# Reordered key and value projection jobs in the attention pass, with a retimed prologue and context schedule and merged normalise instructions on GpSimd

A Trainium2 kernel in raw Bass, reviewed for correctness before it was run.

## The reference

~~~python
import numpy as np
import jax
import jax.numpy as jnp
def _softmax(x, axis=-1):
    return jax.nn.softmax(x, axis=axis)
def _gelu(x):
    return jax.nn.gelu(x, approximate=True)
def _silu(x):
    return jax.nn.silu(x)
def _sigmoid(x):
    return jax.nn.sigmoid(x)
def _layernorm(x, axis=-1, eps=1e-05):
    m = jnp.mean(x, axis=axis, keepdims=True)
    v = jnp.var(x, axis=axis, keepdims=True)
    return (x - m) / jnp.sqrt(v + eps)
def _scatter_add(tgt, idx, src, axis=0):
    return tgt.at[idx].add(src)
def _segment_sum(src, seg, n):
    return jax.ops.segment_sum(src, seg, n)
kernel_name = 'mk_xattn_ffn_d1_seqx_r4_2b3bef'
def setup_inputs(seed: int=0):
    np.random.seed(seed)
    _w = jnp.asarray
    def _rec_inputs():
        import jax
        import jax.numpy as jnp
        _rk = jax.random.key(seed)
        x = -0.0003929 + 0.9999 * jax.random.normal(jax.random.fold_in(_rk, 1), (8, 512, 512), jnp.float32)
        _lenS = 512 - jax.random.randint(jax.random.fold_in(_rk, 7), (8,), 0, max(1, 512 // 4) + 1, jnp.int32)
        _lenS2 = 1601 - jax.random.randint(jax.random.fold_in(_rk, 8), (8,), 0, max(1, 1601 // 4) + 1, jnp.int32)
        _ctx_2048P = jax.random.normal(jax.random.fold_in(_rk, 11), (8, 16, 512), jnp.float32)
        _ctx_2048c = jax.random.dirichlet(jax.random.fold_in(_rk, 511), 0.3 * jnp.ones((16,), jnp.float32), (8, 1601))
        _ctx_2048t = jnp.einsum('bsk,bkd->bsd', _ctx_2048c, _ctx_2048P)
        _ctx_2048t = _ctx_2048t * jax.lax.rsqrt(jnp.mean(jnp.square(_ctx_2048t)) + 1e-12) * 0.953939
        ctx_2048 = -0.000514642 + 1.00011 * (_ctx_2048t + 0.3 * jax.random.normal(jax.random.fold_in(_rk, 611), (8, 1601, 512), jnp.float32))
        return (x, ctx_2048)
    x, ctx_2048 = _rec_inputs()
    def _L0_xattn_setup():
        import jax, jax.numpy as jnp
        import numpy as np
        NUM_HEADS = 16
        def _qdq(x):
            s = jnp.maximum(jnp.max(jnp.abs(x), axis=-1, keepdims=True) / 127.0, 1e-08)
            return jnp.clip(jnp.round(x / s), -127.0, 127.0) * s
        key = jax.random.key(seed)
        ks = jax.random.split(key, 8)
        B, N, M, D = (2, 1024, 128, 512)
        w_std = 0.02
        return {'x': jax.random.normal(ks[0], (B, N, D), jnp.float32), 'cond': jax.random.normal(ks[1], (B, M, D), jnp.float32), 'wq': jax.random.normal(ks[2], (D, D), jnp.float32) * w_std, 'bq': jax.random.normal(ks[3], (D,), jnp.float32) * w_std, 'wkv': jax.random.normal(ks[4], (2 * D, D), jnp.float32) * w_std, 'bkv': jax.random.normal(ks[5], (2 * D,), jnp.float32) * w_std, 'wp': jax.random.normal(ks[6], (D, D), jnp.float32) * w_std, 'bp': jax.random.normal(ks[7], (D,), jnp.float32) * w_std}
    _L0_xattn_all = _L0_xattn_setup()
    _L0_xattn_in = {k: v for k, v in _L0_xattn_all.items() if k in ('wq', 'bq', 'wkv', 'bkv', 'wp', 'bp')}
    del _L0_xattn_all
    def _L0_ffn_setup():
        import jax, jax.numpy as jnp
        import numpy as np
        B, S, D = (4, 512, 512)
        E, K, M = (8, 2, 256)
        key = jax.random.key(seed)
        k0, k1, k2, k3, k4 = jax.random.split(key, 5)
        d_scale = D ** (-0.5)
        m_scale = M ** (-0.5)
        return {'x': jax.random.normal(k0, (B, S, D), jnp.float32), 'w_gate': jax.random.normal(k1, (D, E), jnp.float32) * d_scale, 'wi_0': jax.random.normal(k2, (E, D, M), jnp.float32) * d_scale, 'wi_1': jax.random.normal(k3, (E, D, M), jnp.float32) * d_scale, 'wo': jax.random.normal(k4, (E, M, D), jnp.float32) * m_scale}
    _L0_ffn_all = _L0_ffn_setup()
    _L0_ffn_in = {k: v for k, v in _L0_ffn_all.items() if k in ('w_gate', 'wi_0', 'wi_1', 'wo')}
    del _L0_ffn_all
    return {'x': x, 'ctx_2048': ctx_2048, 'L0_xattn_wq': _L0_xattn_in['wq'], 'L0_xattn_bq': _L0_xattn_in['bq'], 'L0_xattn_wkv': _L0_xattn_in['wkv'], 'L0_xattn_bkv': _L0_xattn_in['bkv'], 'L0_xattn_wp': _L0_xattn_in['wp'], 'L0_xattn_bp': _L0_xattn_in['bp'], 'L0_ffn_w_gate': _L0_ffn_in['w_gate'], 'L0_ffn_wi_0': _L0_ffn_in['wi_0'], 'L0_ffn_wi_1': _L0_ffn_in['wi_1'], 'L0_ffn_wo': _L0_ffn_in['wo']}
def reference(x, ctx_2048, L0_xattn_wq, L0_xattn_bq, L0_xattn_wkv, L0_xattn_bkv, L0_xattn_wp, L0_xattn_bp, L0_ffn_w_gate, L0_ffn_wi_0, L0_ffn_wi_1, L0_ffn_wo):
    import jax
    import jax.numpy as jnp
    def _L0_xattn_ref(x, cond, wq, bq, wkv, bkv, wp, bp):
        import jax, jax.numpy as jnp
        import numpy as np
        NUM_HEADS = 16
        def _qdq(x):
            s = jnp.maximum(jnp.max(jnp.abs(x), axis=-1, keepdims=True) / 127.0, 1e-08)
            return jnp.clip(jnp.round(x / s), -127.0, 127.0) * s
        B, N, C = x.shape
        M = cond.shape[1]
        H = NUM_HEADS
        Dh = C // H
        q = _qdq(x) @ _qdq(wq).T + bq
        kv = cond @ wkv.T + bkv
        k, v = jnp.split(kv, 2, axis=-1)
        q = q.reshape(B, N, H, Dh)
        k = k.reshape(B, M, H, Dh)
        v = v.reshape(B, M, H, Dh)
        scale = 1.0 / np.sqrt(Dh)
        attn = jax.nn.softmax(jnp.einsum('bnhd,bmhd->bhnm', q, k) * scale, axis=-1)
        o = jnp.einsum('bhnm,bmhd->bnhd', attn, v).reshape(B, N, C)
        out = _qdq(o) @ _qdq(wp).T + bp
        return out
    def _L0_ffn_ref(x, w_gate, wi_0, wi_1, wo):
        import jax, jax.numpy as jnp
        import numpy as np
        B, S, D = (4, 512, 512)
        E, K, M = (8, 2, 256)
        b, s, d = x.shape
        e = w_gate.shape[1]
        xf = x.reshape(-1, d)
        logits = jnp.dot(xf, w_gate)
        top_logits, top_idx = jax.lax.top_k(logits, K)
        weights = jax.nn.softmax(top_logits, axis=-1)
        flat_idx = top_idx.reshape(-1)
        sort_order = jnp.argsort(flat_idx)
        token_ids = sort_order // K
        sorted_x = jnp.take(xf, token_ids, axis=0)
        group_sizes = jnp.bincount(flat_idx, length=E).astype(jnp.int32)
        h0 = jax.lax.ragged_dot(sorted_x, wi_0, group_sizes)
        h1 = jax.lax.ragged_dot(sorted_x, wi_1, group_sizes)
        inter = jax.nn.silu(h0) * h1
        out_sorted = jax.lax.ragged_dot(inter, wo, group_sizes)
        unsort = jnp.argsort(sort_order)
        out = jnp.take(out_sorted, unsort, axis=0).reshape(-1, K, d)
        out = jnp.einsum('tkd,tk->td', out, weights)
        return out.reshape(b, s, d)
    x = x + _L0_xattn_ref(_layernorm(x, axis=-1), ctx_2048, L0_xattn_wq, L0_xattn_bq, L0_xattn_wkv, L0_xattn_bkv, L0_xattn_wp, L0_xattn_bp)
    x = x + _L0_ffn_ref(_layernorm(x, axis=-1), L0_ffn_w_gate, L0_ffn_wi_0, L0_ffn_wi_1, L0_ffn_wo)
    return x
_drawn_inputs = setup_inputs
def setup_inputs(seed=0):
    import zlib
    import numpy as np
    out = dict(_drawn_inputs(seed))
    spreads = {}
    factors = {'L0_xattn_bq': 38.053}
    for name, (base, spread) in spreads.items():
        noise = np.random.default_rng([zlib.crc32(name.encode()), seed]).standard_normal(out[name].shape)
        drawn = base * np.exp(spread * noise) if base else spread * noise
        out[name] = jnp.asarray(drawn.astype(out[name].dtype))
    for name, factor in factors.items():
        out[name] = (out[name] * factor).astype(out[name].dtype)
    return out
~~~

## The kernel before

This version passed the check below.

Parts that the change does not touch are left out, as marked.

~~~python
import itertools
from contextlib import ExitStack, contextmanager
import concourse.bass as bass
from concourse import mybir
F32 = mybir.dt.float32
F16 = mybir.dt.float16
BF16 = mybir.dt.bfloat16
I32 = mybir.dt.int32
U32 = mybir.dt.uint32
ALU = mybir.AluOpType
ACT = mybir.ActivationFunctionType
AX = mybir.AxisListType
P = 128
B, N, C = 8, 512, 512
M = 1601
H, DH = 16, 32
E, TOPK, FF = 8, 2, 256
CC = C // P
QT = N // P
HB = P // DH
NBLK = H // HB
KT = -(-M // P)
TAIL = M - (KT - 1) * P
VC = 2 * DH + 1
WSCALE = 64.0
EPS = 1e-5
ROUND = 12582912.0
QMAX = 127.0
@contextmanager
def phase(nc):
    with ExitStack() as held:
        sems = []
        def sem(name):
            sems.append(held.enter_context(nc.semaphore(name)))
# ... lines 35 to 47 left out
def sbuf(nc, held, name, shape, dt):
    return held.enter_context(nc.sbuf_tensor(name, shape, dt))
def banks(nc, held, names, dt=F32):
    n = 512 if dt == F32 else 1024
    return [held.enter_context(nc.psum_tensor(x, [P, n], dt)) for x in names]
# ... lines 53 to 131 left out
            for c in range(CC):
                sp.dma_start(raw[:, c, :], wkv_t[c * P:(c + 1) * P, :]).then_inc(loaded, 16)
        @block.vector
        def _(dve):
            dve.wait_ge(loaded, 16 * CC)
            for c in range(CC):
                dve.tensor_scalar(wkv[:, 0, c, :], raw[:, c, :], WSCALE, None, ALU.mult).then_inc(high, 1)
            for c in range(CC):
                dve.wait_ge(high, c + 1)
                dve.scalar_tensor_tensor(out=wkv[:, 1, c, :], in0=raw[:, c, :], scalar=WSCALE,
                                         in1=wkv[:, 0, c, :], op0=ALU.mult, op1=ALU.subtract)
def inverse_std(dve, done, var, std, rstd, tmp):
    done(dve.reciprocal(rstd, std))
    done(dve.tensor_tensor(tmp, rstd, rstd, ALU.mult))
    done(dve.scalar_tensor_tensor(out=tmp, in0=var, scalar=EPS, in1=tmp, op0=ALU.add, op1=ALU.mult))
    done(dve.tensor_scalar(tmp, tmp, -0.5, 1.5, ALU.mult, ALU.add))
    done(dve.tensor_tensor(rstd, rstd, tmp, ALU.mult))
ROUNDS = 4
TERMS = 3
GROUP = 2
GROUPS = -(-KT // GROUP)
SLOTS = HB * GROUPS
UNITS = B * NBLK
LAST = UNITS * SLOTS
LAG = 3
NP = 4
KEY_CUTS = [0, 512, 896, 1280, M]
RANGE_TILES = [range(KEY_CUTS[r] // P, -(-KEY_CUTS[r + 1] // P)) for r in range(4)]
STACK_CUTS = [0, KEY_CUTS[3], M]
LATE_GROUP = KEY_CUTS[3] // (GROUP * P)
NRAW = 4
BANKS = 3
SUM_LOW, SUM_HIGH = 0.5, float(2 ** 20)
OUT_HIGH = 1e30
TT = B * N // P
TILES = 72
assert TILES * P >= B * N * TOPK + E * (P - 1)
def group_tiles(g):
    return range(GROUP * g, min(GROUP * g + GROUP, KT))
def rows_of(kt):
    return P if kt < KT - 1 else TAIL
def steps_of(job):
    kind, _, r = job
    width = KEY_CUTS[r + 1] - KEY_CUTS[r] if kind == "k" else P
    return [width] * (TERMS * CC * (1 if kind == "k" else len(RANGE_TILES[r])))
OUT_SLOTS = dict(load=-6, bias=-2, round=0, ints=3, turn=6, stats=22)
OUT_SLOTS_END = dict(load=0, bias=4, round=0, ints=1, turn=2, stats=8)
NORM_SLOTS = dict(centre=0, high=1, low=2, xn_turn=7, xn_store=6)
NORM_SLOTS_END = dict(centre=0, high=1, low=2, xn_turn=3, xn_store=3)
QUANT_SLOTS = dict(q_round=0, q_ints=3, q_turn=6)
QUANT_SLOTS_FIRST = dict(q_round=0, q_ints=1, q_turn=2)
FOLLOWS = {
    "gate": dict(logits=1), "project": dict(y=1, x2=2, x2_store=8), "turn": dict(turned=1, project=4),
    "xn_turn": dict(xn_copy=1, gate=4), "q_turn": dict(q_turned=1), "q_project": dict(q_u=1, q_high=4, q_low=5, q_store=8),
}
FOLLOWS_END = {
    "gate": dict(logits=1), "project": dict(y=1, x2=2, x2_store=3), "turn": dict(turned=1, project=2),
    "xn_turn": dict(xn_copy=1, gate=2), "q_turn": dict(q_turned=1), "q_project": dict(q_u=1, q_high=2, q_low=3, q_store=5),
}
FIRST, END = -48, LAST + 48
class Plan:
    def __init__(self):
        self.table = {}
        for b in range(B):
            at = (NBLK * (b - 1)) * SLOTS if b else FIRST
            main = b > 0
            self.put("q_load", b, 0, at)
            self.put("q_aggregate", b, 0, at + (14 if main else 12))
            self.put("q_norm", b, 0, at + (15 if main else 12))
            self.put("q_scales", b, 0, at + (34 if main else 18))
            self.put("sx_store", b, 0, at + (36 if main else 18))
            self.put("sx_load", b, 0, at + (43 if main else 19))
            for m in range(QT):
                self.put("q_stats", b, m, at + (6 + 2 * m if main else 8 + m))
                self.put("q_centre", b, m, at + (24 + 2 * m if main else 13 + m))
                self.put("q_amax", b, m, at + (27 + 2 * m if main else 14 + m))
                for name, d in (QUANT_SLOTS if main else QUANT_SLOTS_FIRST).items():
                    self.put(name, b, m, at + d + (36 + 12 * m if main else 19 + 2 * m))
            for kb in range(NBLK):
                self.put("q_project", b, kb, at + (82 + 4 * kb if main else 30 + 2 * kb))
            at = NBLK * (b + 1) * SLOTS
            main = b + 1 < B
            self.put("scales", b, 0, at + (26 if main else 10))
            self.put("aggregate", b, 0, at + (88 if main else 29))
            self.put("norm", b, 0, at + (88 if main else 29))
            for m in range(QT):
                self.put("amax", b, m, at + (18 + 2 * m if main else 6 + m))
                for name, d in (OUT_SLOTS if main else OUT_SLOTS_END).items():
                    self.put(name, b, m, at + d + (28 + 12 * m if main else 11 + 3 * m))
                for name, d in (NORM_SLOTS if main else NORM_SLOTS_END).items():
                    self.put(name, b, m, at + d + (100 + 8 * m if main else 30 + 3 * m))
            for r in range(4):
                for c in range(CC):
                    at = (NBLK * b - 2) * SLOTS + 12 + 7 * r + (0, 2, 3, 5)[c] if b else FIRST + 6 + 2 * (CC * r + c)
                    self.put("context", b, CC * r + c, at)
                    self.put("context_load", b, CC * r + c, at - 6 if b else FIRST)
        slices = {}
        self.end = {}
        for u in range(UNITS):
            new = [(kind, u, r) for r in range(4) for kind in "kv"]
            if u == 0:
                for job in new:
                    at = FIRST + 18 + 6 * job[2] + (2 if job[0] == "v" else 0)
                    slices.setdefault(at, []).extend((job, m) for m in range(len(steps_of(job))))
                    self.end[job] = at
                continue
            at = (u - 1) * SLOTS
            load = [len(group_tiles(s % GROUPS)) for s in range(SLOTS)]
            total = sum(sum(steps_of(job)) for job in new)
            slot_end = [sum(load[:s + 1]) * total / sum(load) for s in range(SLOTS)]
            spent = 0
            for job in new:
                for m, step in enumerate(steps_of(job)):
                    spent += step
                    s = at + min(sum(e < spent - 0.5 for e in slot_end), SLOTS - 1)
                    slices.setdefault(s, []).append((job, m))
                self.end[job] = s
        for job, s in self.end.items():
            self.put(job[0] + "_ends", job[1], job[2], s + 1)
            if job[0] == "k" and job[2] >= 2:
                self.put("stack", job[1], job[2] - 2, s + 3)
        for v in range(UNITS):
            self.put("normalise", v, 0, (v + 1) * SLOTS + (16 if v % NBLK == 2 else 5))
            self.put("queries", v, 0, (v - 1) * SLOTS + 16 if v else -4)
        self.work, self.bank, self.turn, self.finish = {}, {}, {}, {}
        free_from, count = [FIRST] * BANKS, [0] * BANKS
        waiting, alone_until = [], FIRST
        def start(job, until):
            n = min(range(BANKS), key=lambda n: free_from[n])
            self.bank[job], self.turn[job] = n, count[n]
            count[n] += 1
            free_from[n] = until
        for s in range(FIRST, END):
            inside = 0 <= s < LAST
            for job, m in slices.get(s, []):
# ... lines 267 to 270 left out
                if m == len(steps_of(job)) - 1:
                    self.finish[job] = len(self.finish) + 1
            for kind in FOLLOWS:
                waiting += [(kind, b, m) for b, m in self.at(kind, s)]
            while waiting and min(free_from) <= s and (not inside or alone_until <= s):
                job = waiting.pop(0)
# ... lines 277 to 283 left out
    def put(self, name, b, m, s):
        assert FIRST <= s < END, (name, b, m, s)
        self.table.setdefault((name, s), []).append((b, m))
    def at(self, name, s):
        return self.table.get((name, s), [])
def attention_pass(nc, k, t):
    plan = Plan()
    with phase(nc) as (block, sem):
        scores, shifted, lows, used = (sem("a_" + x) for x in ("scores", "exp", "lows", "used"))
        projected, highs = sem("a_projected"), sem("a_highs")
        free = [sem(f"a_free{n}") for n in range(BANKS)]
        keys_in = [[sem(f"a_keys_in{h}{n}") for n in range(2)] for h in range(2)]
# ... lines 296 to 328 left out
        def _(sp):
            def load_queries(v):
                sp.wait_ge(q_out[v % 2], 32 * (v // 2 + 1))
                if v >= 2:
                    sp.wait_ge(scores, SLOTS * (v - 1))
                b, kb = v // NBLK, v % NBLK
                for s in range(TERMS):
                    sp.dma_start(t["q_stack"][v % 2][s * DH:(s + 1) * DH, :, :],
                                 t["q_t"][1 if s == 2 else 0, kb, :, b * N:(b + 1) * N]
                                 .rearrange("(j d) n -> d j n", d=DH)).then_inc(queries_in[v % 2], 16)
            def stack_keys(u, h):
                wait_freed(sp, ("k", u, 2 + h))
                a, e = STACK_CUTS[h], STACK_CUTS[h + 1]
                for j in range(HB):
                    for s in range(TERMS):
                        sp.dma_start(t["k_stack"][u % 2][s * DH:(s + 1) * DH, j, a:e],
                                     t["k_parts"][j * DH:(j + 1) * DH, s % 2, a:e]).then_inc(keys_in[h][u % 2], 16)
            def load_context(b, n):
                p = b * 4 * CC + n
# ... lines 348 to 351 left out
                sp.dma_start(t["ctx_raw"][p % NRAW][:, 0:e - a],
                             t["ctx_t"][b, c * P:(c + 1) * P, a:e]).then_inc(ctx_in[p % NRAW], 16)
            for s in range(FIRST, END):
                for b, _ in plan.at("q_load", s):
                    if b >= 1:
                        for n in range(2):
                            sp.wait_ge(q_out[n], 32 * (NBLK // 2) * b)
                    sp.dma_start(t["xm"][:, :, :],
                                 t["x"][b * N:(b + 1) * N, :].rearrange("(t p) c -> p t c", p=P)).then_inc(q_in, 16)
# ... lines 361 to 371 left out
                for b, _ in plan.at("sx_load", s):
                    sp.wait_ge(sx_out, 16 * (b + 1))
                    if b >= 1:
                        wait_freed(sp, ("q_project", b - 1, NBLK - 1))
                    sp.dma_start(t["sx_row"][:, :],
                                 t["sx"][b * N:(b + 1) * N][None, :].to_broadcast([P, N])).then_inc(sx_in, 16)
                for b, kb in plan.at("q_store", s):
                    i = b * NBLK + kb
                    sp.wait_ge(q_low, i + 1)
                    sp.dma_start(t["q_t"][:, kb, :, b * N:(b + 1) * N].rearrange("s p n -> p s n"),
# ... lines 382 to 399 left out
        def _(pe):
            def do_scores(s):
                v, j, g = s // SLOTS, s % SLOTS // GROUPS, s % GROUPS
                if s >= 2:
                    pe.wait_ge(shifted, s - 1)
                if s % SLOTS == 0:
                    pe.wait_ge(keys_in[0][v % 2], 16 * TERMS * HB * (v // 2 + 1))
                    pe.wait_ge(queries_in[v % 2], 16 * TERMS * (v // 2 + 1))
                if s % SLOTS == LATE_GROUP:
                    pe.wait_ge(keys_in[1][v % 2], 16 * TERMS * HB * (v // 2 + 1))
                for n, kt in enumerate(group_tiles(g)):
                    r = rows_of(kt)
                    mm = pe.matmul(t["ps_s"][s % 2][0:r, n * N:(n + 1) * N],
                                   t["k_stack"][v % 2][0:TERMS * DH, j, kt * P:kt * P + r],
                                   t["q_stack"][v % 2][0:TERMS * DH, j, :], start=True, stop=True)
                mm.then_inc(scores, 1)
            def begin(job):
                if plan.turn[job] >= 1:
                    pe.wait_ge(freed(job), plan.turn[job])
            def project_keys(job, m):
                _, u, r = job
                c, term = m // TERMS, m % TERMS
                w_part, x_part = (0, 0, 1)[term], (0, 1, 0)[term]
                c0, a, e = u % NBLK * P, KEY_CUTS[r], KEY_CUTS[r + 1]
                if m == 0:
                    begin(job)
                    pe.wait_ge(ctx_split, CC * (4 * (u // NBLK) + r + 1))
                mm = pe.matmul(bank(job)[:, 0:e - a], t["wkv"][:, w_part, c, c0:c0 + P], t["ctx"][:, x_part, c, a:e],
                               start=(m == 0), stop=(m == TERMS * CC - 1))
                if m == TERMS * CC - 1:
                    mm.then_inc(projected, 1)
            def project_values(job, m):
                _, u, r = job
                n, m = m // (TERMS * CC), m % (TERMS * CC)
                kt = RANGE_TILES[r][n]
                c0 = C + u % NBLK * P
                c, term = m // TERMS, m % TERMS
                w_part, x_part = (0, 0, 1)[term], (0, 1, 0)[term]
# ... lines 438 to 498 left out
            def do_values(s):
                v, j, g = s // SLOTS, s % SLOTS // GROUPS, s % GROUPS
                head = s // GROUPS
                pe.wait_ge(lows, s + 1)
# ... lines 503 to 505 left out
                for n, kt in enumerate(group_tiles(g)):
                    r = rows_of(kt)
                    if j == 0 and kt * P in KEY_CUTS:
                        wait_freed(pe, ("v", v, KEY_CUTS.index(kt * P)))
                    val = t["v"][v % 2][0:r, kt, j, :]
                    for low, part in enumerate((p_high, t["p_low"][s % NP])):
# ... lines 512 to 516 left out
                mm.then_inc(used, 1)
            for s in range(FIRST, END):
                if 0 <= s < LAST:
                    do_scores(s)
# ... lines 521 to 540 left out
        def _(act):
            def exponentials(s):
# ... lines 543 to 548 left out
                act.activation(t["p"][s % NP][0:r, 0:len(tiles) * N], t["ps_s"][s % 2][0:r, 0:len(tiles) * N],
                               ACT.Exp, scale=float(DH) ** -0.5 / WSCALE).then_inc(shifted, 1)
            def keys_high(u, r):
                a, e = KEY_CUTS[r], KEY_CUTS[r + 1]
                wait_matmuls(act, ("k", u, r))
                if u >= 1 and r == 0:
                    act.wait_ge(keys_in[0][(u - 1) % 2], 16 * TERMS * HB * ((u - 1) // 2 + 1))
                if u >= 1 and r == 3:
                    act.wait_ge(keys_in[1][(u - 1) % 2], 16 * TERMS * HB * ((u - 1) // 2 + 1))
                act.activation(t["k_parts"][:, 0, a:e], bank(("k", u, r))[:, 0:e - a], ACT.Identity,
                               bias=t["bk"][:, u % NBLK:u % NBLK + 1]).then_inc(highs, 1)
            def values_high(u, r):
                tiles = RANGE_TILES[r]
                wait_matmuls(act, ("v", u, r))
                if u >= 2 and r == 0:
                    act.wait_ge(used, SLOTS * (u - 1))
                act.copy(t["v"][u % 2][:, tiles[0]:tiles[-1] + 1, :, :].rearrange("p t h c -> p (t h) c")[:, :, 0:DH],
                         bank(("v", u, r))[:, 0:len(tiles) * P].rearrange("p (t d) -> p t d", d=DH)).then_inc(highs, 1)
            def copy_out(head):
                v, j = head // HB, head % HB
                act.wait_ge(used, GROUPS * (head + 1))
                if j == 0 and v >= 2:
# ... lines 571 to 573 left out
            def context_high(b, n):
# ... lines 575 to 578 left out
                if b >= 1 and c == 0:
                    wait_matmuls(act, ("v", NBLK * b - 1, r))
                act.copy(t["ctx"][:, 0, c, a:e], t["ctx_raw"][p % NRAW][:, 0:e - a]).then_inc(ctx_high, 1)
            for s in range(FIRST, END):
                if s > LAG and (s - LAG) % GROUPS == 0 and s <= LAST + LAG:
                    copy_out((s - LAG) // GROUPS - 1)
# ... lines 585 to 603 left out
                for b, m in plan.at("q_turned", s):
                    job = ("q_turn", b, m)
                    wait_matmuls(act, job)
                    if b >= 1 and m == 0:
                        wait_matmuls(act, ("q_project", b - 1, NBLK - 1))
                    act.copy(t["xq_t"][:, :, m * P:(m + 1) * P],
                             bank(job)[:, :].bitcast(BF16)[:, 0:C].rearrange("p (c n) -> p c n", c=CC)).then_inc(freed(job), 1)
                for b, kb in plan.at("q_high", s):
                    i = b * NBLK + kb
                    wait_freed(act, ("q_project", b, kb))
                    if i >= 2:
# ... lines 615 to 637 left out
                for b, m in plan.at("high", s):
                    i = b * QT + m
                    act.wait_ge(centred, i + 1)
                    if i >= 2:
                        act.wait_ge(xn_out[i % 2], 16 * (i // 2))
                        wait_matmuls(act, ("xn_turn", (i - 2) // QT, (i - 2) % QT))
                    act.activation(t["xn_parts"][i % 2][:, 0, :], t["o_full"][b % 2][:, m, :], ACT.Identity,
                                   scale=t["rstd"][:, m:m + 1]).then_inc(xn_high, 1)
                for b, m in plan.at("xn_copy", s):
                    i = b * QT + m
                    job = ("xn_turn", b, m)
                    wait_matmuls(act, job)
                    if i >= 2:
                        wait_matmuls(act, ("gate", (i - 2) // QT, (i - 2) % QT))
                    act.copy(t["xn_t"][i % 2][:, :, :, :].rearrange("p s c n -> p (s c n)"),
                             bank(job)[:, :].bitcast(F16)).then_inc(freed(job), 1)
        @block.vector
        def _(dve):
            done = Steps(dve, dve_step)
            def low_probabilities(s):
                g = s % GROUPS
                tiles = group_tiles(g)
                r, n = rows_of(tiles[-1]), len(tiles) * N
                dve.wait_ge(shifted, s + 1)
                full = t["p"][s % NP][0:r, 0:n]
                high = full.bitcast(BF16).rearrange("p (n two) -> p n two", two=2)[:, :, 1]
                dve.tensor_tensor(t["p_low"][s % NP][0:r, 0:n], full, high, ALU.subtract).then_inc(lows, 1)
            def keys_low(u, r):
                job = ("k", u, r)
                a, e = KEY_CUTS[r], KEY_CUTS[r + 1]
                dve.wait_ge(highs, 8 * u + 2 * r + 1)
                dve.scalar_tensor_tensor(out=t["k_parts"][:, 1, a:e], in0=bank(job)[:, 0:e - a],
                                         scalar=t["bk"][:, u % NBLK:u % NBLK + 1], in1=t["k_parts"][:, 0, a:e],
                                         op0=ALU.add, op1=ALU.subtract).then_inc(freed(job), 1)
            def values_low(u, r):
                job = ("v", u, r)
                tiles = RANGE_TILES[r]
                v = t["v"][u % 2][:, tiles[0]:tiles[-1] + 1, :, :].rearrange("p t h c -> p (t h) c")
                dve.wait_ge(highs, 8 * u + 2 * r + 2)
                dve.tensor_tensor(v[:, :, DH:2 * DH],
                                  bank(job)[:, 0:len(tiles) * P].rearrange("p (t d) -> p t d", d=DH),
                                  v[:, :, 0:DH], ALU.subtract).then_inc(freed(job), 1)
            def invert(v):
                dve.wait_ge(out_copied, HB * (v + 1))
                dve.reciprocal(t["o_inv"][:, v, :, :], t["o_sums"][v % 2][:, :, :, 2 * DH]).then_inc(inverted, 1)
            def guess_inverse(var, v, rstd):
                done(dve.tensor_scalar(v, var, EPS, None, ALU.add))
                return dve.tensor_scalar(rstd.bitcast(I32), v.bitcast(I32), -0.5, float(0x5F3759DF), ALU.mult, ALU.add)
            dve.memset(t["ctx"][:, :, :, M:KT * P], 0.0).then_inc(padded, 1)
            dve.memset(t["unround"][:, :], -ROUND)
            for n in range(2):
                last = dve.memset(t["v"][n][:, :, :, 2 * DH], WSCALE)
            done(last)
            for s in range(FIRST, END):
                if 0 <= s < LAST:
                    low_probabilities(s)
                for u, r in plan.at("k_ends", s):
                    keys_low(u, r)
                for u, r in plan.at("v_ends", s):
                    values_low(u, r)
                if s > LAG + 2 and (s - LAG - 2) % SLOTS == 0 and s <= LAST + LAG + 2:
                    invert((s - LAG - 2) // SLOTS - 1)
                for b, n in plan.at("context", s):
                    if b == 0:
                        context_low(dve, b, n)
                for b, m in plan.at("q_stats", s):
                    dve.wait_ge(q_in, 16 * (b + 1))
                    done(dve.bn_stats(t["st"][:, m, :], t["xm"][:, m, :]))
                for b, _ in plan.at("q_aggregate", s):
# ... lines 707 to 738 left out
                for b, kb in plan.at("q_low", s):
                    i = b * NBLK + kb
                    dve.wait_ge(q_high, i + 1)
                    dve.scalar_tensor_tensor(out=t["q_parts"][i % 2][:, 1, :], in0=t["xm"][:, kb, :],
                                             scalar=t["bq"][:, kb:kb + 1], in1=t["q_parts"][i % 2][:, 0, :],
                                             op0=ALU.add, op1=ALU.subtract).then_inc(q_low, 1)
                for b, m in plan.at("amax", s):
                    dve.wait_ge(out_ready, NBLK * (b + 1))
                    done(dve.tensor_reduce(t["o_amax"][:, m:m + 1], t["o_full"][b % 2][:, m, :], AX.X, ALU.max,
                                           apply_absolute_value=True))
# ... lines 749 to 764 left out
                    mv = t["moments"][:, b * QT:(b + 1) * QT, :]
                    for m in range(QT):
                        last = dve.bn_aggr(mv[:, m, :], t["st"][:, QT + m, :])
                    done(last)
                    if b >= 1:
                        dve.wait_ge(xn_high, b * QT)
                    guess_inverse(mv[:, :, 1], t["var"][:, :], t["rstd"][:, :]).then_inc(measured, 1)
                for b, m in plan.at("low", s):
                    i = b * QT + m
                    dve.wait_ge(rooted, b + 1)
                    dve.wait_ge(xn_high, i + 1)
                    dve.scalar_tensor_tensor(out=t["xn_parts"][i % 2][:, 1, :], in0=t["o_full"][b % 2][:, m, :],
                                             scalar=t["rstd"][:, m:m + 1], in1=t["xn_parts"][i % 2][:, 0, :],
                                             op0=ALU.mult, op1=ALU.subtract).then_inc(xn_low, 1)
                for b, m in plan.at("logits", s):
                    job = ("gate", b, m)
                    wait_matmuls(dve, job)
                    dve.tensor_reduce(t["logits"][:, b * QT + m, :],
                                      bank(job)[:, 0:2 * E].rearrange("p (two e) -> p e two", two=2), AX.X,
                                      ALU.add).then_inc(freed(job), 1)
        @block.gpsimd
        def _(pool):
            out_done = Steps(pool, out_step)
            def normalise(v):
                b, kb = v // NBLK, v % NBLK
                sums, out = t["o_sums"][v % 2], t["o_full"][b % 2][:, :, kb * P:(kb + 1) * P]
                heads = out.rearrange("p q (j d) -> p j q d", d=DH)
                pool.wait_ge(out_copied, HB * (v + 1))
                if kb == 0 and b >= 2:
                    pool.wait_ge(xn_low, QT * (b - 1))
                for j in range(HB):
                    last = pool.tensor_tensor(heads[:, j], sums[:, j, :, 0:DH], sums[:, j, :, DH:2 * DH], ALU.add)
                out_done(last)
                pool.wait_ge(inverted, v + 1)
                for j in range(HB):
                    last = pool.tensor_tensor(heads[:, j], heads[:, j],
                                              t["o_inv"][:, v, j, :, None].to_broadcast([P, QT, DH]), ALU.mult)
                out_done(last)
                pool.tensor_tensor(out, out, t["bv_row"][:, None, kb * P:(kb + 1) * P].to_broadcast([P, QT, P]),
                                   ALU.add).then_inc(out_ready, 1)
            def inverse_std(v, rstd):
                r = t["rstd_tmp"][:, :]
                for n in range(3):
                    out_done(pool.tensor_tensor(r, rstd, rstd, ALU.mult))
                    out_done(pool.tensor_tensor(r, r, v, ALU.mult))
                    out_done(pool.tensor_scalar(r, r, -0.5, 1.5, ALU.mult, ALU.add))
                    last = pool.tensor_tensor(rstd, rstd, r, ALU.mult)
                    if n < 2:
                        out_done(last)
                return last
            for s in range(FIRST, END):
                for b, n in plan.at("context", s):
                    if b >= 1:
                        context_low(pool, b, n)
                for b, _ in plan.at("q_norm", s):
                    pool.wait_ge(q_measured, b + 1)
                    if b >= 1:
                        pool.wait_ge(q_centred, b * QT)
                        pool.wait_ge(q_scaled, 2 * b)
                    out_done(pool.tensor_scalar(t["q_nmean"][:, :], t["q_mv"][:, :, 0], -1.0, None, ALU.mult))
                    inverse_std(t["q_var"][:, :], t["q_rstd"][:, :]).then_inc(q_rooted, 1)
                for b, _ in plan.at("norm", s):
                    mv = t["moments"][:, b * QT:(b + 1) * QT, :]
                    pool.wait_ge(measured, b + 1)
                    if b >= 1:
                        pool.wait_ge(xn_low, b * QT)
                    out_done(pool.tensor_scalar(t["nmean"][:, :], mv[:, :, 0], -1.0, None, ALU.mult))
                    inverse_std(t["var"][:, :], t["rstd"][:, :]).then_inc(rooted, 1)
                for v, _ in plan.at("normalise", s):
# ... lines 834 to 845 left out
def attention(nc, k, t):
    with ExitStack() as held:
# ... lines 848 to 850 left out
        t["ctx_raw"] = [sb(f"ctx_raw{n}", [P, 512]) for n in range(NRAW)]
        t["v"] = [sb(f"v{n}", [P, KT, HB, VC], F16) for n in range(2)]
        t["k_stack"] = [sb(f"k_stack{n}", [TERMS * DH, HB, M], F16) for n in range(2)]
        t["k_parts"] = sb("k_parts", [P, 2, M], F16)
        t["p"] = [sb(f"p{n}", [P, GROUP * N]) for n in range(NP)]
        t["p_low"] = [sb(f"p_low{n}", [P, GROUP * N], F16) for n in range(NP)]
        t["q_stack"] = [sb(f"q_stack{n}", [TERMS * DH, HB, N], F16) for n in range(2)]
        t["o_sums"] = [sb(f"o_sums{n}", [P, HB, QT, VC]) for n in range(2)]
        t["o_full"] = [sb(f"o_full{n}", [P, QT, C]) for n in range(2)]
        t["oq"], t["oq_t"] = sb("oq", [P, C], BF16), sb("oq_t", [P, CC, P], BF16)
# ... lines 861 to 870 left out
        t["ps_s"] = [held.enter_context(nc.psum_tensor(f"ps_s{n}", [P, GROUP * N], F32)) for n in range(2)]
# ... lines 872 to 874 left out
def judge_range(nc, k, t):
    with ExitStack() as held, phase(nc) as (block, sem):
        sb = lambda name, shape: sbuf(nc, held, "j_" + name, shape, F32)
        fine, finite = sb("fine", [P, UNITS * HB * QT]), sb("finite", [P, TT])
        worst, fit = sb("worst", [P, 2]), sb("fit", [P, 1])
        ps = banks(nc, held, ["j_ps"])[0]
        step, ready, summed = sem("j_step"), sem("j_ready"), sem("j_summed")
        @block.vector
        def _(dve):
            done = Steps(dve, step)
            inv = t["o_inv"][:, :, :, :].rearrange("p u j q -> p (u j q)")
            means = t["moments"][:, :, 0]
            dve.tensor_scalar(fine[:, :], inv, 1.0 / (SUM_HIGH * WSCALE), None, ALU.is_ge)
# ... lines 888 to 901 left out
def attention_with_maximum(nc, k, t):
    ROUNDS = [range(0, 8), range(8, KT)]
    with ExitStack() as held:
# ... lines 905 to 917 left out
        ps_s = held.enter_context(nc.psum_tensor("g_ps_s", [P, 2048], F32))
        ps_t = held.enter_context(nc.psum_tensor("g_ps_t", [P, 1024], F32))
        ps_p, ps_o = banks(nc, held, ["g_ps_p", "g_ps_o"])
        with nc.Fori(0, B) as b, nc.Fori(0, NBLK) as kb, phase(nc) as (block, sem):
# ... lines 922 to 926 left out
            STEPS = [(j, n) for j in range(HB) for n in range(QT)]
            scale = float(DH) ** -0.5
            @block.sync
            def _(sp):
# ... lines 931 to 933 left out
                with nc.allow_non_contiguous_dma(reason="one bias for each partition"):
                    sp.dma_start(bk[:, :], t["bkv"][bass.ds(kb * P, P)].rearrange("(p a) -> p a", a=1)).then_inc(loaded, 16)
                sp.dma_start(bv[:, :], t["bkv"][bass.ds(kb * P + C, P)][None, :].to_broadcast([P, P])).then_inc(loaded, 16)
                with nc.allow_non_contiguous_dma(reason="one bias for each partition"):
                    sp.dma_start(bq[:, :], t["bq_in"][bass.ds(kb * P, P)].rearrange("(p a) -> p a", a=1)).then_inc(loaded, 16)
# ... lines 939 to 943 left out
            def _(pe):
# ... lines 945 to 960 left out
                for i, (j, n) in enumerate(STEPS):
                    if i > 0:
                        pe.wait_ge(raised, i)
                    for a in range(0, M, 512):
                        e = min(a + 512, M)
                        last = pe.matmul(ps_s[:, a:e], q_t[j * DH:(j + 1) * DH, n * P:(n + 1) * P],
                                         k_t[j * DH:(j + 1) * DH, a:e], start=True, stop=True)
                    last.then_inc(scored, 1)
                    pe.wait_ge(raised, i + 1)
# ... lines 970 to 979 left out
                    for kt in range(KT):
                        r = rows_of(kt)
                        last = pe.matmul(ps_o[:, 0:DH], prob_t[0:r, kt, :], v[0:r, kt, j * DH:(j + 1) * DH],
                                         start=(kt == 0), stop=(kt == KT - 1))
                    last.then_inc(weighed, 1)
# ... lines 985 to 1031 left out
def project_outputs(nc, k, t):
    with ExitStack() as held:
# ... lines 1034 to 1048 left out
        with nc.Fori(0, B // ROUNDS) as i, phase(nc) as (block, sem):
# ... lines 1050 to 1079 left out
            def _(pool):
                def add_bias(n):
                    pool.wait_ge(x_in[n % 2], 16 * (n // 2 + 1))
                    pool.tensor_tensor(xin[n % 2][:, :, :], xin[n % 2][:, :, :],
                                       t["bp_row"][:, None, :].to_broadcast([P, QT, C]), ALU.add).then_inc(biased, 1)
                add_bias(0)
                for n in range(ROUNDS):
# ... lines 1087 to 1224 left out
PIECES = 3
MB = FF // P
def route(nc, k, t):
    with ExitStack() as held, phase(nc) as (block, sem):
# ... lines 1229 to 1296 left out
        def _(act):
# ... lines 1298 to 1303 left out
            act.copy(lane[:, :, :], lane_i[:, :, :].to_broadcast([P, P, TT]))
            act.copy(number[:, :, :], number_i[:, :, :].to_broadcast([P, TILES, TT])).then_inc(spread, 1)
            act.wait_ge(gap_ready, 1)
            act.activation(ratio[:, :], gap[:, :], ACT.Exp, scale=1.0 / WSCALE).then_inc(ratio_ready, 1)
# ... lines 1308 to 1435 left out
NX = 4
NY = 4
# ... lines 1438 to 1573 left out
def combine(nc, t):
    with ExitStack() as held, phase(nc) as (block, sem):
        NB = 4
# ... lines 1577 to 1609 left out
def program(nc, x, ctx_t, wq, bq, wkv_t, bkv, wp, bp, w_gate, wi_0, wi_1, w_out, out):
# ... lines 1611 to 1622 left out
    ):
        t[name] = nc.dram_tensor("d_" + name, shape, dt).ap()
    with ExitStack() as held:
# ... lines 1626 to 1632 left out
        with ExitStack() as outputs:
# ... lines 1634 to 1637 left out
            with ExitStack() as early:
# ... lines 1639 to 1642 left out
                with ExitStack() as first, phase(nc) as (block, sem):
# ... lines 1644 to 1646 left out
                    def _(sp):
                        sp.dma_start(t["bp_row"][:, :], bp[None, :].to_broadcast([P, C])).then_inc(rows_in, 16)
                        sp.dma_start(t["bv_row"][:, :], bkv[C:2 * C][None, :].to_broadcast([P, C])).then_inc(rows_in, 16)
                        sp.dma_start(gate_raw[:, :, :], w_gate.rearrange("(c p) e -> p c e", p=P)).then_inc(rows_in, 16)
                        with nc.allow_non_contiguous_dma(reason="one bias for each partition"):
# ... lines 1652 to 1678 left out
        t["res_in"] = held.enter_context(nc.semaphore("res_in"))
        run_experts(nc, k, t)
        combine(nc, t)
def kernel(**inputs):
# ... lines 1683 to 1692 left out
    for name, axes in order:
        a = _np.ascontiguousarray(_np.transpose(_np.asarray(inputs[name]), axes))
        arrays[f"in_{name}_dram"] = a
        args.append(nc.dram_tensor(f"in_{name}_dram", a.shape, _mybir.dt.from_np(a.dtype), kind="ExternalInput").ap())
    args.append(nc.dram_tensor("out_0_dram", (B, N, C), F32, kind="ExternalOutput").ap())
# ... lines 1698 to 1701 left out
~~~

## The change

The change moves each unit's key projections k1, k2 and k3 one place earlier among the value projections through one `JOB_ORDER` list, so that the stacked keys are ready earlier. The prologue slots of unit 0 and the `highs` thresholds now follow that list, and the context split of later batches moves two slots later to suit the later value jobs. On GpSimd, the per-head loops in `normalise` become one four-head instruction for the add and one for the multiply.

~~~diff
--- before.py
+++ after.py
@@ -158,8 +158,9 @@
 KEY_CUTS = [0, 512, 896, 1280, M]
 RANGE_TILES = [range(KEY_CUTS[r] // P, -(-KEY_CUTS[r + 1] // P)) for r in range(4)]
 STACK_CUTS = [0, KEY_CUTS[3], M]
 LATE_GROUP = KEY_CUTS[3] // (GROUP * P)
+JOB_ORDER = [("k", 0), ("k", 1), ("v", 0), ("k", 2), ("v", 1), ("k", 3), ("v", 2), ("v", 3)]
 NRAW = 4
 BANKS = 3
 SUM_LOW, SUM_HIGH = 0.5, float(2 ** 20)
 OUT_HIGH = 1e30
@@ -221,18 +222,18 @@
                 for name, d in (NORM_SLOTS if main else NORM_SLOTS_END).items():
                     self.put(name, b, m, at + d + (100 + 8 * m if main else 30 + 3 * m))
             for r in range(4):
                 for c in range(CC):
-                    at = (NBLK * b - 2) * SLOTS + 12 + 7 * r + (0, 2, 3, 5)[c] if b else FIRST + 6 + 2 * (CC * r + c)
+                    at = (NBLK * b - 2) * SLOTS + 14 + 7 * r + (0, 2, 3, 5)[c] if b else FIRST + 6 + 2 * (CC * r + c)
                     self.put("context", b, CC * r + c, at)
                     self.put("context_load", b, CC * r + c, at - 6 if b else FIRST)
         slices = {}
         self.end = {}
         for u in range(UNITS):
-            new = [(kind, u, r) for r in range(4) for kind in "kv"]
+            new = [(kind, u, r) for kind, r in JOB_ORDER]
             if u == 0:
                 for job in new:
-                    at = FIRST + 18 + 6 * job[2] + (2 if job[0] == "v" else 0)
+                    at = FIRST + 18 + (0, 4, 6, 10, 12, 16, 18, 20)[new.index(job)]
                     slices.setdefault(at, []).extend((job, m) for m in range(len(steps_of(job))))
                     self.end[job] = at
                 continue
             at = (u - 1) * SLOTS
@@ -664,17 +665,17 @@
                 dve.tensor_tensor(t["p_low"][s % NP][0:r, 0:n], full, high, ALU.subtract).then_inc(lows, 1)
             def keys_low(u, r):
                 job = ("k", u, r)
                 a, e = KEY_CUTS[r], KEY_CUTS[r + 1]
-                dve.wait_ge(highs, 8 * u + 2 * r + 1)
+                dve.wait_ge(highs, 8 * u + JOB_ORDER.index(("k", r)) + 1)
                 dve.scalar_tensor_tensor(out=t["k_parts"][:, 1, a:e], in0=bank(job)[:, 0:e - a],
                                          scalar=t["bk"][:, u % NBLK:u % NBLK + 1], in1=t["k_parts"][:, 0, a:e],
                                          op0=ALU.add, op1=ALU.subtract).then_inc(freed(job), 1)
             def values_low(u, r):
                 job = ("v", u, r)
                 tiles = RANGE_TILES[r]
                 v = t["v"][u % 2][:, tiles[0]:tiles[-1] + 1, :, :].rearrange("p t h c -> p (t h) c")
-                dve.wait_ge(highs, 8 * u + 2 * r + 2)
+                dve.wait_ge(highs, 8 * u + JOB_ORDER.index(("v", r)) + 1)
                 dve.tensor_tensor(v[:, :, DH:2 * DH],
                                   bank(job)[:, 0:len(tiles) * P].rearrange("p (t d) -> p t d", d=DH),
                                   v[:, :, 0:DH], ALU.subtract).then_inc(freed(job), 1)
             def invert(v):
@@ -791,16 +792,12 @@
                 heads = out.rearrange("p q (j d) -> p j q d", d=DH)
                 pool.wait_ge(out_copied, HB * (v + 1))
                 if kb == 0 and b >= 2:
                     pool.wait_ge(xn_low, QT * (b - 1))
-                for j in range(HB):
-                    last = pool.tensor_tensor(heads[:, j], sums[:, j, :, 0:DH], sums[:, j, :, DH:2 * DH], ALU.add)
-                out_done(last)
+                out_done(pool.tensor_tensor(heads, sums[:, :, :, 0:DH], sums[:, :, :, DH:2 * DH], ALU.add))
                 pool.wait_ge(inverted, v + 1)
-                for j in range(HB):
-                    last = pool.tensor_tensor(heads[:, j], heads[:, j],
-                                              t["o_inv"][:, v, j, :, None].to_broadcast([P, QT, DH]), ALU.mult)
-                out_done(last)
+                out_done(pool.tensor_tensor(heads, heads, t["o_inv"][:, v, :, :, None].to_broadcast([P, HB, QT, DH]),
+                                            ALU.mult))
                 pool.tensor_tensor(out, out, t["bv_row"][:, None, kb * P:(kb + 1) * P].to_broadcast([P, QT, P]),
                                    ALU.add).then_inc(out_ready, 1)
             def inverse_std(v, rstd):
                 r = t["rstd_tmp"][:, :]
~~~

## The check

The check is the build for the chip, then a run in the instruction-level simulator with its race detector on. The run must end, and the outputs must be finite and agree with the reference within bounds. The ways it can end:

A. it passes
B. a data race: two accesses to the same memory (SBUF, PSUM or DRAM) that nothing orders, a PSUM bank conflict among them
C. a semaphore race: a wait that different increments can meet, or an increment or clear that is not ordered with a wait and can change what the wait sees
D. deadlock or hang: instructions wait on each other for ever, whether the build finds the cycle, the simulator stops, or the run times out
E. NaN or inf turns up in an output or on the way
F. wrong values: finite, but they differ from the reference by more than the check allows
G. a read of memory that was never written or still holds another tile's data, or an access out of bounds
H. the build refuses the kernel: no space, an operand or instruction that the hardware rules do not allow, or a check of the builder such as low-precision accumulation
I. the chip stops the program with an error

## The review, before the run

**`highs` counts.** ACT raises `highs` once per job, and DVE waits for `8 * u + JOB_ORDER.index(...) + 1`. This needs ACT to finish jobs in list order.
- For u ≥ 1 the jobs cost 6144, 4608, 6144, 4608, 4608, 3852, 4608 and 4608 column-steps. A full slot carries about 1507, so no two jobs end in one slot.
- For u = 0 the offsets are all distinct.
- The counts therefore match the order.

**Context of batches b ≥ 1.** Slots here are relative to `(NBLK*b-2)*SLOTS`.
- The previous unit's v0 to v3 end near slots 12, 18, 24 and 27. The ranges are overwritten from 14, 21, 28 and 35, and `wait_matmuls(act, ("v", NBLK * b - 1, r))` guards the overwrite.
- The next unit's k0 to k3 start near 28, 32, 40 and 46. Their context is finished at 19, 26, 33 and 40. This is safe.

**Key stacking.** `stack_keys` waits for k2 or k3 to be freed. k0 and k1 still come earlier on both ACT and DVE, so they are covered as before.

**PSUM banks.** Consecutive jobs overlap two banks at most, and `begin` waits on `freed`. Reordering does not raise that number.

**`normalise`.** `heads` is `p j q d` with three free dimensions. `sums[:, :, :, 0:DH]` has the same shape, and `o_inv[:, v, :, :, None]` broadcasts to `[P, HB, QT, DH]`. Elements and arithmetic are unchanged. `out_done` still orders the three steps, at one completion per step as before.

**Prologue of unit 0.** This deserves the least trust, because the job slots moved while the batch-0 context slots did not. Slots below are relative to `FIRST`. Context piece (r, c) is at `FIRST + 6 + 2 * (CC * r + c)`, and a job's `_ends` entry is one slot after the job.

| job | old slot | new slot | last context piece of its range | new `k_ends` |
|---|---|---|---|---|
| k0 | 18 | 18 | 12 | 19 |
| k1 | 24 | 22 | 20 | 23 |
| k2 | 30 | 28 | 28 | 29 |
| k3 | 36 | 34 | 36 | 35 |

k2 shares a slot with its last context piece. That is harmless, because its `keys_low` comes one slot later.

k3 is different. Before the change, PE reached k3 in slot 36, the last piece was split in slot 36, and `keys_low(0, 3)` came in slot 37. Now the chain is as follows.

1. PE at slot 34 executes `pe.wait_ge(ctx_split, CC * (4 * (u // NBLK) + r + 1))`, which is 16. That needs all sixteen context pieces of batch 0, taking one increment per `context_low` call; its body is not shown, but sixteen calls against a threshold of sixteen fit that.
2. DVE at slot 35 reaches `keys_low(0, 3)` and waits for `highs >= 6`. The sixth increment is ACT's `keys_high(0, 3)`. ACT's next job is v2, at slot 37, so nothing else can supply it.
3. ACT's `keys_high(0, 3)` executes `wait_matmuls(act, ("k", u, r))`. It needs the last k3 matmul, which PE has not begun.
4. The sixteenth piece, n = 15, is split by `context_low(dve, b, n)` at slot 36. On DVE's in-order queue that comes after the blocked `keys_low`.

DVE waits for ACT, ACT for PE, and PE for a later DVE instruction. Buffer depth cannot help, since the cycle is in program order. The Trainium skill's page "Debugging Trainium Hangs" names an unsatisfiable set of semaphore waits as one cause of a kernel hang. The cycle stands before slot 0, so no score is computed and `normalise` never runs.

The remaining doubt lies in omitted lines: `context_low`, and how PE walks `plan.work`. The visible threshold of 16 and the visible DVE loop order leave little room.

Chances: A 4%, B 1%, C 1%, D 91%, E 0%, F 1%, G 1%, H 1%, I 0%.

Forecast: D

## The result

The version deadlocked.

~~~text
DeadlockException: Deadlock detected!
simulate(): machine quiescent with 32 timeline(s) still parked — deadlock:
  core 0 I-2107: parked on DeviceAcquire { device: Engine { engine: PE, component: WAIT_STAGE }, role: OTHER, parts: DeviceParts { mask: 65535, mode: 0 } }
  core 0 I-2107: parked on SemWait { wait: SyncWait { sync_type: semaphore, id: 138, ant_name: Some("a_ctx_split"), wait_mode: sem_ge_imm, wait_value: Some(16), wait_reg: None }, receive_overhead_ns: 29 }
  core 0 I-2108: parked on DeviceAcquire { device: Engine { engine: PE, component: WAIT_STAGE }, role: OTHER, parts: DeviceParts { mask: 65535, mode: 0 } }
  core 0 I-2109: parked on DeviceAcquire { device: Engine { engine: PE, component: WAIT_STAGE }, role: OTHER, parts: DeviceParts { mask: 65535, mode: 0 } }
  core 0 I-2110: parked on DeviceAcquire { device: Engine { engine: PE, component: WAIT_STAGE }, role: OTHER, parts: DeviceParts { mask: 65535, mode: 0 } }
  core 0 I-2111: parked on DeviceAcquire { device: Engine { engine: PE, component: WAIT_STAGE }, role: OTHER, parts: DeviceParts { mask: 65535, mode: 0 } }
  core 0 I-2112: parked on DeviceAcquire { device: Engine { engine: PE, component: WAIT_STAGE }, role: OTHER, parts: DeviceParts { mask: 65535, mode: 0 } }
  core 0 I-2113: parked on DeviceAcquire { device: Engine { engine: PE, component: WAIT_STAGE }, role: OTHER, parts: DeviceParts { mask: 65535, mode: 0 } }
  core 0 I-2114: parked on DeviceAcquire { device: Engine { engine: PE, component: WAIT_STAGE }, role: OTHER, parts: DeviceParts { mask: 65535, mode: 0 } }
  core 0 I-27453: parked on SemWait { wait: SyncWait { sync_type: semaphore, id: 122, ant_name: Some("a_projected"), wait_mode: sem_ge_imm, wait_value: Some(12), wait_reg: None }, receive_overhead_ns: 8 }
  core 0 I-27455: parked on DeviceAcquire { device: Engine { engine: Activation, component: WAIT_STAGE }, role: OTHER, parts: DeviceParts { mask: 65535, mode: 0 } }
  core 0 I-27457: parked on DeviceAcquire { device: Engine { engine: Activation, component: WAIT_STAGE }, role: OTHER, parts: DeviceParts { mask: 65535, mode: 0 } }
  core 0 I-32168: parked on SemWait { wait: SyncWait { sync_type: semaphore, id: 123, ant_name: Some("a_highs"), wait_m
~~~

## The repair

A later version passed the same check. Against the failing version:

~~~diff
--- before.py
+++ after.py
@@ -226,19 +226,19 @@
                     at = (NBLK * b - 2) * SLOTS + 14 + 7 * r + (0, 2, 3, 5)[c] if b else FIRST + 6 + 2 * (CC * r + c)
                     self.put("context", b, CC * r + c, at)
                     self.put("context_load", b, CC * r + c, at - 6 if b else FIRST)
         slices = {}
         self.end = {}
         for u in range(UNITS):
             new = [(kind, u, r) for kind, r in JOB_ORDER]
             if u == 0:
                 for job in new:
-                    at = FIRST + 18 + (0, 4, 6, 10, 12, 16, 18, 20)[new.index(job)]
+                    at = FIRST + 18 + (0, 6, 8, 12, 14, 18, 20, 22)[new.index(job)]
                     slices.setdefault(at, []).extend((job, m) for m in range(len(steps_of(job))))
                     self.end[job] = at
                 continue
             at = (u - 1) * SLOTS
             load = [len(group_tiles(s % GROUPS)) for s in range(SLOTS)]
             total = sum(sum(steps_of(job)) for job in new)
             slot_end = [sum(load[:s + 1]) * total / sum(load) for s in range(SLOTS)]
             spent = 0
             for job in new:
~~~

## Why

**The fault.** The new line `at = FIRST + 18 + (0, 4, 6, 10, 12, 16, 18, 20)[new.index(job)]` moved unit 0's job `("k", 0, 3)` from slot `FIRST + 36` to `FIRST + 34`. The schedule of batch 0's context pieces was left alone: `FIRST + 6 + 2 * (CC * r + c)`. Its last piece, r = 3 and c = 3 (n = 15), is still at 6 + 2 * 15 = `FIRST + 36`. Slots below are relative to `FIRST`.

**Code order on each engine:**
- PE, slot 34: `project_keys` for k3 waits at `pe.wait_ge(ctx_split, CC * (4 * (u // NBLK) + r + 1))`, which is 4 * 4 = 16, before the first matmul.
- ACT: `keys_high(0, 3)` is taken to run from the `k_ends` entry of slot 35; its dispatch is in omitted lines. It first waits for the last k3 matmul.
- DVE, slot 35: `keys_low(0, 3)` waits for `highs` to reach 8 * 0 + 5 + 1 = 6.
- DVE, slot 36: `context_low(dve, b, n)` for n = 15 stands later in the same queue than that `keys_low`.

**Who waits for whom.** Fifteen pieces have been scheduled on DVE by slot 34. PE needs the sixteenth. DVE cannot reach it, because the earlier `keys_low` waits for the sixth `highs`. That increment is ACT's, and ACT waits for matmuls that PE has not begun.

**The message.** It shows `a_ctx_split` with `Some(16)`, which is PE's wait. It shows `a_projected` with `Some(12)`. k3 is the sixth of the key and value jobs. Four `q_turn` jobs (slots 21 to 27) and two `q_project` jobs (30 and 32) come before it if each starts in its own slot, so k3 is the twelfth to finish. It also shows a wait on `a_highs`, whose visible waiters are `keys_low` and `values_low` on DVE. The printed text breaks off before that value.

**The repair.** The offsets become `(0, 6, 8, 12, 14, 18, 20, 22)`. k3 returns to slot 36 and its `keys_low` to slot 37. DVE now passes `context_low` for n = 15 in slot 36 before it waits for k3's `highs`. PE gets its sixteenth increment, ACT gets its matmuls, and the cycle is gone. This is a cure: no wait was weakened or dropped.

Slot 35 would not have been enough. `keys_low` would then fall in slot 36, and the DVE loop visits `k_ends` before `context` within a slot (not run). The moves of k1 (22 to 24) and k2 (28 to 30) are not required by the visible order. k1's last piece is at slot 20; k2's is at 28, ahead of a `keys_low` at 29. They restore the old key slots. All four value jobs move on by two slots as well, so v0, v1 and v2 stay two slots behind k1, k2 and k3, and v3 two behind v2.

The `highs` thresholds, the `14 + 7 * r` context shift for later batches and the merged `normalise` instructions did not cause the hang. The repair keeps all three.

**Not settled.** ACT's dispatch of `keys_high` and `context_high`, and the body of `context_low`, lie in omitted lines. If ACT also makes the high part of piece 15 in slot 36, and `context_low` waits for it, a second cycle closes through ACT's own queue. The repair removes that one too.

## On a chip

A chip would hang as well, since the cycle is made of semaphore waits and program order, not of a rule that only the checker applies. This rests on the code and on the Trainium skill's page "TensorE: Matmul & The Clock Gate", which says that ScalarE and VectorE queues are strictly first in, first out and that TensorE reorders only weight loads, not matmuls. No chip run is shown.

## The review in hindsight

The forecast and the named cycle were right. What decided it was the table that set each key job's new slot beside the last context piece of its range. k3 at 34 against a piece at 36 was the only row where `keys_low` came before the piece it indirectly needs. The review then compared positions on DVE's one queue instead of asking only whether enough increments exist in total. Sixteen `context_low` calls do meet a threshold of sixteen, so a pure count would have passed.

Its treatment of k2 was also sound: sharing a slot with the last piece is harmless because `keys_low` follows one slot later.

One flaw is small but real. The remaining doubt is given as `context_low` and the walk over `plan.work`. Steps 2 and 3 also rest on ACT running `keys_high` from `k_ends`, and that dispatch is among the omitted lines. The same lines might hold ACT's `context_high` for the last piece, a second way for the cycle to close, which the review did not mention. Neither point changes the outcome.

## What to carry to other kernels

When jobs in a static schedule are moved earlier, list every producer their waits depend on and compare slots again, especially in a prologue that has its own table. On each in-order engine, the instruction that supplies a wait must come before any instruction on that engine that depends, through other engines, on the wait being met. A correct total of increments does not show this; check the position in the queue too, down to the order of the loops inside one slot.
